# A change to a kernel

A Trainium2 kernel in raw Bass. Each change is traced through the code before it is run; then its result is given, and at the end why.

## The inputs

From the reference program:

~~~python
kernel_name = 'mk_sandwich_d1_jaxref_r8_7ae69b'
~~~

The reference program's inputs, by name, type and shape:

~~~text
L0_attn_x: float32 [2, 2048, 128]
L0_attn_qkv_w: float32 [128, 384]
L0_attn_qkv_b: float32 [384]
L0_attn_rq_w: float32 [128, 32]
L0_attn_rq_b: float32 [32]
L0_attn_rkv_w: float32 [128, 64]
L0_attn_rkv_b: float32 [64]
L0_attn_rout_w: float32 [32, 128]
L0_attn_rout_b: float32 [128]
L0_attn_out_w: float32 [128, 128]
L0_attn_out_b: float32 [128]
L0_attn_gl_w: float32 [8, 1]
L0_attn_gr_w: float32 [8, 1]
L0_ffn_W_router: float32 [128, 4]
L0_ffn_W1: float32 [4, 128, 512]
L0_ffn_b1: float32 [4, 512]
L0_ffn_Wo: float32 [512, 128]
L0_ffn_bo: float32 [128]
L0_ffn_ln_gamma: float32 [128]
L0_ffn_ln_beta: float32 [128]
~~~

## The kernel

This version passes the check below. Parts that the changes do not touch are left out, as marked.

~~~python
from contextlib import ExitStack
import concourse.bass as bass
from concourse import mybir
F32 = mybir.dt.float32
BF16 = mybir.dt.bfloat16
F32R = mybir.dt.float32r
ACT = mybir.ActivationFunctionType
ALU = mybir.AluOpType
AX = mybir.AxisListType
P = 128
B, S, D = 2, 2048, 128
T = B * S
NB = T // P
BB = S // P
H, HD = 16, 8
LH, LHD, LD = 4, 8, 32
NLAT = 64
LCH = S // NLAT
PC = P // LCH
E, I = 4, 512
IT = I // P
CH = 512
NCH = T // CH
CT = CH // P
RING = 8
# ... lines 26 to 33 stand in the diff
MROW = 96
KALL = MROW + 2
NEG = -float(2 ** 100)
SCALE = HD ** -0.5
VW = HD + 1
UN = H // 2
SELECTED = (0, 2, 3, 4, 6)
EPS = 1e-5
LN_EPS = 1e-12
class Step:
    def __init__(self, i, k, period, count):
        self.i, self.k, self.period, self.count = i, k, period, count
    def __add__(self, d):
        return Step(self.i, self.k + d, self.period, self.count)
    def __sub__(self, d):
        return self + (-d)
    def mod(self, m):
        return self.k % m
    def times(self, a, b=0):
        if isinstance(self.i, int):
            return a * (self.period * self.i + self.k) + b
        return self.i * (a * self.period) + (a * self.k + b)
    def over(self, m, a=1, b=0):
        whole = a * (self.k // m) + b
        return whole if isinstance(self.i, int) else self.i * (a * self.period // m) + whole
    @property
    def live(self):
        return not isinstance(self.i, int) or 0 <= self.period * self.i + self.k < self.count
LAG = 5
class Signal:
    def __init__(self, sem, owner, per=1):
        self.sem, self.owner, self.per, self.credit = sem, owner, per, LAG * per
    def after(self, step, k=None):
        k = self.per if k is None else k
        if isinstance(step.i, int) and step.times(1) >= step.count:
            step, k = Step(0, step.count - 1, step.period, step.count), self.per
        value = step.times(self.per, k + self.credit)
        return max(value, 0) if isinstance(value, int) else value
def stand(eng, passed):
    eng.sem_inc(passed, 1)
def keep_warm(nc, bank, filler, count):
    for _ in range(count):
        nc.tensor.matmul(bank, filler[:, 0:P], filler[:], start=True, stop=True)
def open_signals(eng, name, signals):
    for sig in signals:
        if sig.owner == name:
            eng.sem_inc(sig.sem, sig.credit)
class Held:
    def __init__(self, sb, sb_attend):
        self.of_ffn(sb)
        self.of_attend(sb_attend)
    def of_attend(self, sb):
        self.wout = sb("wout", [D, D])
# ... lines 87 to 106 stand in the diff
        self.wr = sb("wr", [D, E])
# ... lines 108 to 121 stand in the diff
        self.gamma = sb("gamma", [P, D])
        self.beta = sb("beta", [P, D])
class InputNorm:
    def __init__(self, nc, sb, sem, X, eps_col, mhalf):
        self.nc, self.X, self.eps_col, self.mhalf = nc, X, eps_col, mhalf
# ... lines 127 to 143 left out
    def deviations(self, pool, n):
# ... lines 145 to 149 left out
        self.nc.gpsimd.tensor_tensor(self.rstd[:, u], self.ve[:], self.mhalf[:], ALU.pow).then_inc(self.s_rs.sem, 1)
# ... lines 151 to 158 left out
def load_parts(sp, n, side, held, scratch, s_load):
    r = n.mod(RING)
    src, dst = bass.ds(n.times(P), LC * P), slice(r * P, (r + LC) * P)
    tile, order = ((held.qst, PARTS_Q), (held.kst, PARTS_K))[side]
    for row, part in enumerate(order):
# ... lines 164 to 174 stand in the diff
             c_ident, c_maskq, c_maskk, c_valid, c_heads, c_latrow, c_latcol, c_inpool, c_sel, c_third, c_prio, out):
    with ExitStack() as ctx:
        def sb(name, shape, dt=F32):
# ... lines 178 to 184 stand in the diff
        ident = sb("ident", [P, P])
        identb = sb("identb", [P, P], BF16)
        eps_col = sb("eps_col", [P, CT])
        eps12_col = sb("eps12_col", [P, CT])
# ... lines 189 to 224 stand in the diff
        def ps(name, shape, dt=F32):
            return ctx.enter_context(nc.psum_tensor(name, shape, dt))
        def sem(name):
            return ctx.enter_context(nc.semaphore(name))
        signals = []
# ... lines 230 to 236 stand in the diff
        wrout = sb("wrout", [LD, D])
        bq = sb("bq", [P, 1])
        bk = sb("bk", [P, 1])
        bv = sb("bv", [P, D])
        brq = sb("brq", [LD, 1])
        brk = sb("brk", [LD, 1])
        brv = sb("brv", [LD, 1])
        head_rows = sb("head_rows", [LD, LH])
        warm = sb("warm", [P, CT])
        stats = sb("stats", [P, 2, CT, 6])
        mv = sb("mv", [P, 2, CT, 2])
        var_eps = sb("var_eps", [P, 2, CT])
# ... lines 249 to 258 stand in the diff
        rvT = sb("rvT", [LD, B * NLAT])
        rv_bd = sb("rv_bd", [LD, B, LH, NLAT])
        psT = [ps(f"psT{u}", [P, CH]) for u in range(2)]
        psQ = ps("psQ", [P, CH])
        psK = ps("psK", [P, CH])
        psV = ps("psV", [P, CH])
        psR = ps("psR", [P, CH])
        psL = ps("psL", [P, CH])
        psW = ps("psW", [P, CH])
# ... lines 268 to 274 stand in the diff
        s_rstd = signal("s_rstd", "pool", 2)
        s_xn = signal("s_xn", "dve")
        s_xT = signal("s_xT", "pe")
# ... lines 278 to 286 left out
        s_vt = signal("s_vt", "dve")
# ... lines 288 to 291 left out
        s_clear_late = sem("s_clear_late")
        s_ones = sem("s_ones")
        s_prep = sem("s_prep")
        s_lat = sem("s_lat")
        s_latc = sem("s_latc")
# ... lines 297 to 313 left out
        def clear(eng, first, last, tiles=(), tokens=slice(0, RING * P), done=s_clear):
            for tile in tiles or (held.qst, held.kst):
                eng.memset(tile[:, first:last, tokens].bitcast(F32), 0.0).then_inc(done, 1)
        block = ctx.enter_context(nc.Block())
        @block.sync
        def _(sp):
            for u in range(2):
                sp.sem_inc(s_out[u], STORES)
            def load(c):
                u = c.mod(2)
                sp.dma_start(X[:, bass.ds(c.times(CT), CT), :],
                             x_dram[:, bass.ds(c.times(CT), CT), :]).then_inc(s_x[u], 16)
            for k in range(2):
                load(chunk(0, k))
            def store(c):
                u = c.mod(2)
                cols = bass.ds(c.times(CH), CH)
                for side, parts in enumerate((q_parts, k_parts)):
# ... lines 332 to 340 stand in the diff
            def emit(c):
                if (c + 4).live:
                    sp.wait_ge(s_stats.sem, s_stats.after(c + 2))
                    load(c + 4)
                if isinstance(c.i, int) and c.k < 0:
                    for dst, src in later[c.k + 2::2]:
                        sp.dma_start(dst, src).then_inc(s_later, 16)
                if c.live:
                    store(c)
                if isinstance(c.i, int) and c.k >= NCH - 4:
                    first_blocks(c.k - NCH + 4)
# ... lines 352 to 371 stand in the diff
            nc.vector.memset(filler[:], 1.0).then_inc(s_filler, 1)
# ... lines 373 to 379 stand in the diff
                u = c.mod(2)
                dve.wait_ge(s_x[u], c.over(2, 16, 16))
                dve.wait_ge(s_rstd.sem, s_rstd.after(c - 2))
                for t in range(CT):
                    nc.vector.bn_stats(stats[:, u, t, :], X[:, c.times(CT, t), :]).then_inc(s_stats.sem, 1)
# ... lines 385 to 388 left out
            def norm(c):
# ... lines 390 to 396 left out
            def evacuate(c):
                u = c.mod(2)
                for side, (bias, bank, ready) in enumerate(((bq, psQ, s_q), (bk, psK, s_k))):
                    dve.wait_ge(s_hi.sem, s_hi.after(c, side + 1))
                    dve.wait_ge(s_lo.sem, s_lo.after(c - 2, side + 1))
                    nc.vector.scalar_tensor_tensor(out=resid[:, u, side], in0=bank[:], scalar=bias[:, 0:1],
# ... lines 403 to 411 stand in the diff
                if (c + 2).live:
                    statistics(c + 2)
                if isinstance(c.i, int) and c.k == 0:
                    dve.wait_ge(s_w, all_weights)
                if c.live:
                    evacuate(c)
                if (c + 2).live:
                    norm(c + 2)
            schedule(dve, emit)
            nc.vector.tensor_copy(identb[:], ident[:]).then_inc(s_consts, 1)
            dve.wait_ge(s_pool.sem, s_pool.credit + NCH)
            nc.vector.tensor_scalar(pooled[:], psL[:, 2 * P:2 * P + B * NLAT], 1.0 / LCH, None, ALU.mult).then_inc(s_latc, 1)
            dve.wait_ge(s_later, 16 * len(later))
            dve.wait_ge(s_lat, 2)
            nc.vector.tensor_scalar(rkT[:], psL[0:LD, 0:B * NLAT], brk[:, 0:1], None,
                                    ALU.add).then_inc(s_latc, 1)
            nc.vector.tensor_scalar(rvT[:], psL[0:LD, P:P + B * NLAT], brv[:, 0:1], None,
                                    ALU.add).then_inc(s_latc, 1)
            dve.wait_ge(s_latc, 3)
            rows = head_rows[:].unsqueeze(2).broadcast_to([LD, LH, NLAT])
            def per_head(tile, b):
# ... lines 433 to 445 stand in the diff
            open_signals(pool, "pool", signals)
            pool.wait_ge(s_consts, 4)
            def deviations(c):
# ... lines 449 to 451 left out
                nc.gpsimd.tensor_tensor(var_eps[:, u], mv[:, u, :, 1], eps_col[:], ALU.add).then_inc(s_rstd.sem, 1)
                pool.wait_ge(s_rstd.sem, s_rstd.after(c, 1))
                nc.gpsimd.tensor_tensor(rstd[:, u], var_eps[:, u], mhalf[:], ALU.pow).then_inc(s_rstd.sem, 1)
            def low_parts(c):
                u = c.mod(2)
                for side in range(2):
                    pool.wait_ge(s_mid.sem, s_mid.after(c, side + 1))
# ... lines 459 to 461 left out
            def emit(c):
                if (c + 2).live:
                    deviations(c + 2)
                if c.live:
                    low_parts(c)
# ... lines 467 to 473 stand in the diff
                        clear(nc.gpsimd, *CLEARED[2], (tile,), slice(HALF, RING * P), s_clear_late)
            schedule(pool, emit)
        @block.scalar
        def _(act):
            open_signals(act, "act", signals)
            for dst, src in weights:
                act.dma_start(dst, src).then_inc(s_w, 16)
            act.wait_ge(s_consts, 3)
            nc.scalar.activation(warm[:], eps_col[:], ACT.Copy)
            act.wait_ge(s_w, all_weights)
            def transposed(c):
                u = c.mod(2)
                act.wait_ge(s_xT.sem, s_xT.after(c))
                nc.scalar.activation(xnT[:, u], psT[u][:], ACT.Copy).then_inc(s_xTc.sem, 1)
            def high_parts(c):
                u = c.mod(2)
                act.wait_ge(s_out[u], c.over(2, STORES, STORES))
# ... lines 491 to 494 left out
            def evacuate(c):
# ... lines 496 to 499 left out
                for side in range(2):
                    act.wait_ge(s_res.sem, s_res.after(c, side + 1))
                    nc.scalar.activation(split[:, u, side, 1], resid[:, u, side], ACT.Copy)\
                      .then_inc(s_mid.sem, 1)
            def emit(c):
                if c.live:
                    high_parts(c)
                if (c + 1).live:
                    transposed(c + 1)
                if c.live:
# ... lines 510 to 518 stand in the diff
            pe.wait_ge(s_filler, 1)
            keep_warm(nc, psW[:], filler, 35)
# ... lines 521 to 548 left out
            def emit(c):
                if c.live:
                    products(c)
                if (c + 1).live:
                    transpose(c + 1)
                if c.live:
                    more_products(c)
# ... lines 556 to 558 left out
            pe.wait_ge(s_latc, 1)
# ... lines 560 to 564 left out
            pe.wait_ge(s_latc, 3 + B)
            pe.wait_ge(s_rqs.sem, s_rqs.credit + NCH)
            for b in range(B):
                for g in range(2):
                    last = nc.tensor.matmul(psR[:, (2 * b + g) * D:(2 * b + g + 1) * D],
                                            rv_bd[:, b, 2 * g:2 * g + 2].rearrange("r h l -> r (h l)"),
# ... lines 571 to 577 stand in the diff
        def ps(name, shape, dt=F32):
            return ctx.enter_context(nc.psum_tensor(name, shape, dt))
        def sem(name):
            return ctx.enter_context(nc.semaphore(name))
        signals = []
        def signal(name, owner, per=1):
# ... lines 584 to 593 stand in the diff
        mrest = sb("mrest", [P, H])
        mT = sb("mT", [2 * H, 2, P], BF16)
        probs = sb("probs", [P, UN, 2 * 2 * P])
        pvs = sb("pvs", [P, 2, 4 * P])
        den = sb("den", [P, H])
# ... lines 599 to 622 left out
        psS = [ps(f"psS{u}", [P, 2, 2 * P]) for u in range(2)]
        psST = [ps(f"psST{u}", [P, 2, 2 * P]) for u in range(2)]
# ... lines 625 to 628 left out
        psLS = psA[:, 0:LH * NLAT]
# ... lines 630 to 632 left out
        psM = psB[0:2 * H, 3 * P:3 * P + P // 2].bitcast(BF16)
        s_consts = sem("s_consts2")
        s_pass_dve, s_pass_pe, s_pass_pool = sem("s_pass_dve2"), sem("s_pass_pe2"), sem("s_pass_pool2")
        s_mrow = [sem(f"s_mrow{u}") for u in range(2)]
# ... lines 637 to 643 stand in the diff
        s_max = signal("s_max", "dve", UN)
        s_neg = signal("s_neg", "pool", 3)
# ... lines 646 to 648 left out
        s_exp = signal("s_exp", "act", UN)
# ... lines 650 to 678 left out
        def step(i, k):
            return Step(i, k, RING, NB)
        def chunk(c):
            return Step(0, c, 2, NCH)
        def ring(n, count=1):
            return slice(n.mod(RING) * P, (n.mod(RING) + count) * P)
        FIRST, LAST = -2, NB + 2
        LOOP = 3
        W1_FROM = LOOP + (OCT - 1) * RING
        PREPARE = NB - 2
        def schedule(eng, emit):
            for s in range(FIRST, LAST + 1):
                emit(step(0, s))
# ... lines 692 to 716 stand in the diff
            open_signals(pe, "pe", signals)
            pe.wait_ge(s_consts, CONSTS)
            last_bank = psS[0][:].rearrange("p a k -> p (a k)")
            def scores(n, g):
                pe.wait_ge(s_max.sem, s_max.after(n, g + 1 - 2))
                bank = psS[g % 2]
                for a in range(2):
# ... lines 724 to 728 left out
                    else:
                        nc.tensor.matmul(bank[:, a, 0:P], q, kst[0:KPROD, h, ring(n - 1)], start=True, stop=True)
                        last = nc.tensor.matmul(bank[:, a, P:2 * P], q, kst[0:KPROD, h, ring(n)],
                                                start=True, stop=True)
                last.then_inc(s_S.sem, 1)
# ... lines 734 to 748 stand in the diff
                last.then_inc(s_ST.sem, 1)
            def values(n, G):
                pe.wait_ge(s_exp.sem, s_exp.after(n, 2 * G + 2))
                cleared = [k + 1 for k, unit in enumerate(SELECTED) if unit // 2 == G]
                if cleared:
# ... lines 754 to 767 stand in the diff
                    if (s + 2).live:
                        n = s + 2
                        if g == 0 and n.mod(LC) == 0:
                            pe.wait_ge(s_load[n.mod(RING) // LC], n.over(RING, 16 * LOADS, 16 * LOADS))
# ... lines 772 to 774 left out
                    if s.live:
                        if g == 0:
                            pe.wait_ge(s_mrow[s.mod(2)], s.over(2, 16, 16))
# ... lines 778 to 788 left out
                    if g == 2 and (s + 1).live:
# ... lines 790 to 792 left out
                        nc.tensor.transpose(psM, mparts[:, n.mod(2)].rearrange("p a h -> p (a h)"),
                                            identb[:]).then_inc(s_mT.sem, 1)
                    if g == 2 and (s - 1).live:
                        n = s - 1
                        pe.wait_ge(s_lpTc.sem, s_lpTc.after(n))
# ... lines 798 to 810 stand in the diff
                        nc.tensor.matmul(psLS, lat_row[:],
                                         window.unsqueeze(1).broadcast_to([PC, LH, NLAT]),
# ... lines 813 to 815 left out
                    if g == 3 and (s - 2).live:
# ... lines 817 to 822 left out
                        nc.tensor.transpose(psMix, mixed[:], ident[:]).then_inc(s_mixT.sem, 1)
# ... lines 824 to 842 left out
            keep_warm(nc, last_bank, filler, 11)
        @block.vector
        def _(dve):
            open_signals(dve, "dve", signals + norm.signals)
            nc.vector.memset(psPV[:], 0.0).then_inc(s_consts, 1)
# ... lines 848 to 863 stand in the diff
            def prepare(k):
                b1f, b1hi, b1mid, b1rest, b1rest2 = held.b1f, held.b1hi, held.b1mid, held.b1rest, held.b1rest2
                if k == 0:
                    dve.wait_ge(s_ffn, 16 * len(for_ffn))
# ... lines 868 to 893 left out
            def emit(s):
                for g, a in ((g, a) for g in range(UN) for a in range(2)):
# ... lines 896 to 958 left out
                    if (g, a) == (6, 0) and s.live:
# ... lines 960 to 962 left out
                        if s.mod(RING) == 0:
                            dve.wait_ge(s_lrs.sem, s_lrs.after(s))
                            nc.vector.tensor_scalar(lrs[:], lrs[:], valid[:, 1, bass.ds(s.over(RING), 1)],
                                                    None, ALU.mult).then_inc(s_lval, 1)
                    if (g, a) == (6, 1) and (s - 1).live:
                        n = s - 1
                        dve.wait_ge(s_gated.sem, s_gated.after(n))
                        nc.vector.tensor_reduce(z[:], gated[:], AX.X, ALU.add).then_inc(s_z.sem, 1)
# ... lines 971 to 978 left out
            schedule(dve, emit)
        @block.gpsimd
# ... lines 981 to 989 stand in the diff
                stand(pool, s_pass_pool)
                before, own = (probs[:, g].rearrange("p (a side q) -> p a side q", a=2, side=2)[:, :, side]
                               for side in range(2))
# ... lines 993 to 996 left out
            def emit(s):
# ... lines 998 to 1010 left out
                if (s - 3).live:
# ... lines 1012 to 1017 left out
                    nc.gpsimd.tensor_tensor(yrstd[:], yve[:], mhalf[:, 0:1], ALU.pow).then_inc(s_yrstd.sem, 1)
                if s.live:
                    select(s, SELECTED[0])
                if (s - 2).live:
# ... lines 1022 to 1029 left out
                    nc.gpsimd.tensor_tensor(gdiff[:].rearrange("p (h e) -> p h e", h=H),
                                            diff[:].rearrange("p (h e) -> p h e", h=H),
                                            gate[:, u].unsqueeze(2).broadcast_to([P, H, HD]),
                                            ALU.mult).then_inc(s_mix.sem, 1)
# ... lines 1034 to 1042 stand in the diff
                    select(s, SELECTED[3])
                if (s - 1).live:
                    n = s - 1
# ... lines 1046 to 1048 left out
                    nc.gpsimd.tensor_tensor(gated[:].rearrange("p h (a e) -> p a h e", a=2),
                                            both[:, n.mod(4)].rearrange("p a (h e) -> p a h e", h=H),
                                            glr[:].unsqueeze(2).broadcast_to([P, 2, H, HD]),
                                            ALU.mult).then_inc(s_gated.sem, 1)
# ... lines 1053 to 1057 left out
                if s.live:
                    pool.wait_ge(s_lrs.sem, s_lrs.after(s))
                    if s.mod(RING) == 0:
                        pool.wait_ge(s_lval, s.over(RING, 1, 1))
                    pool.wait_ge(s_lpT.sem, s_lpT.after(s - 1))
                    nc.gpsimd.tensor_tensor(lprob[:].rearrange("p (h l) -> p h l", h=LH), lexp[:],
                                            lrs[:].unsqueeze(2).broadcast_to([P, LH, NLAT]),
                                            ALU.mult).then_inc(s_lprob.sem, 1)
# ... lines 1066 to 1068 left out
        def _(act):
            open_signals(act, "act", signals)
            def emit(s):
                for g in range(UN):
# ... lines 1073 to 1080 stand in the diff
                        act.wait_ge(s_rem.sem, s_rem.after(n - 1))
                        nc.scalar.activation(lprobT[:].rearrange("p f q -> p (f q)"), psLP,
                                             ACT.Copy).then_inc(s_lpTc.sem, 1)
                    if g == 2 and (s + 1).live:
                        n = s + 1
                        act.wait_ge(s_mT.sem, s_mT.after(n))
                        nc.scalar.activation(mT[:, n.mod(2), :], psM, ACT.Copy).then_inc(s_mTc.sem, 1)
                    if g == 2 and (s - 1).live:
# ... lines 1089 to 1091 left out
                        nc.scalar.activation(pvs[:, n.mod(2)], psPV[:], ACT.Copy).then_inc(s_pvs.sem, 1)
# ... lines 1093 to 1117 left out
def ffn(nc, held, norm, ident, filler, eps_col, eps12_col, mhalf, X, out_dram):
    with ExitStack() as ctx:
        def sb(name, shape, dt=F32):
            return ctx.enter_context(nc.sbuf_tensor(name, shape, dt))
        def ps(name, shape, dt=F32):
            return ctx.enter_context(nc.psum_tensor(name, shape, dt))
        def sem(name):
            return ctx.enter_context(nc.semaphore(name))
# ... lines 1126 to 1129 left out
        wr, wo, b1p, sel, prio = held.wr, held.wo, held.b1p, held.sel, held.prio
# ... lines 1131 to 1159 left out
        psR = ps("fpsR", [P, CH])
# ... lines 1161 to 1165 left out
        s_out = [sem(f"s_store{u}") for u in range(2)]
# ... lines 1167 to 1186 left out
        s_rs3 = signal("s_rs3", "pool", 2)
        s_res = signal("s_fres", "dve", 2)
# ... lines 1189 to 1195 stand in the diff
        block = ctx.enter_context(nc.Block())
        @block.sync
        def _(sp):
            def emit(c):
                n = c - 2
                if n.live:
                    u = n.mod(2)
                    sp.wait_ge(s_res.sem, s_res.after(n))
                    sp.dma_start(out_dram[:, bass.ds(n.times(CT), CT), :], res[:, u]).then_inc(s_out[u], 16)
            for u in range(2):
                sp.sem_inc(s_out[u], 16)
            schedule(sp, emit)
            for u in range(2):
                sp.wait_ge(s_out[u], 16 + 16 * (NCH // 2))
        @block.tensor
        def _(pe):
# ... lines 1212 to 1230 left out
            def emit(c):
# ... lines 1232 to 1298 left out
        def _(dve):
# ... lines 1300 to 1332 left out
            def emit(c):
# ... lines 1334 to 1418 left out
        def _(pool):
# ... lines 1420 to 1425 left out
            def emit(c):
                if (c + 2).live and c.live:
                    norm.deviations(pool, c + 2)
                if (c + 1).live:
                    n = c + 1
                    u = n.mod(2)
                    pool.wait_ge(s_xf.sem, s_xf.after(n))
                    pool.wait_ge(s_y.sem, s_y.after(n - 2))
                    nc.gpsimd.tensor_tensor(XF[:, u], xf[:, u], bob[:].unsqueeze(1).broadcast_to([P, CT, D]),
                                            ALU.add).then_inc(s_XF.sem, 1)
                if (c - 2).live:
                    n = c - 2
                    pool.wait_ge(s_st3.sem, s_st3.after(n))
                    deviations(s_rs3, n, 1, mv3, eps_col, rstd3)
                if (c - 1).live:
                    n = c - 1
                    pool.wait_ge(s_st2.sem, s_st2.after(n))
                    deviations(s_rs2, n, 0, mv2, eps12_col, rstd2)
                if (c - 1).live and not last_chunk(c - 1):
                    n = c - 1
                    pool.wait_ge(s_y2.sem, s_y2.after(n))
                    nc.gpsimd.tensor_tensor(y3[:], y2[:], gamma[:].unsqueeze(1).broadcast_to([P, CT, D]),
                                            ALU.mult).then_inc(s_aff.sem, 1)
                    pool.wait_ge(s_aff.sem, s_aff.after(n, 1))
                    pool.wait_ge(s_res.sem, s_res.after(n - 2, 1))
                    nc.gpsimd.tensor_tensor(y4[:, n.mod(2)], y3[:], beta[:].unsqueeze(1).broadcast_to([P, CT, D]),
                                            ALU.add).then_inc(s_aff.sem, 1)
            schedule(pool, emit)
        @block.scalar
        def _(act):
# ... lines 1456 to 1461 left out
            def emit(c):
                n = c + 1
                if n.live:
                    u = n.mod(2)
                    act.wait_ge(s_xfT.sem, s_xfT.after(n))
                    act.wait_ge(s_xe.sem, s_xe.after(n - 2))
                    nc.scalar.activation(xfT[:, u], psT[:], ACT.Copy).then_inc(s_xfTc.sem, 1)
                    act.wait_ge(s_xfTc.sem, s_xfTc.after(n))
                    nc.scalar.activation(xfThi[:, u], xfT[:, u], ACT.Copy).then_inc(s_xfThi.sem, 1)
                if c.live:
                    gelu(c, 0)
                    gelu(c, 1)
                if n.live:
                    act.wait_ge(s_ohT.sem, s_ohT.after(n))
                    act.wait_ge(s_h.sem, s_h.after(n - 2))
                    nc.scalar.activation(onehotT[:, u], psO[0:3 * E, :], ACT.Copy).then_inc(s_ohTc.sem, 1)
                if c.live:
                    gelu(c, 2)
                    gelu(c, 3)
# ... lines 1481 to 1484 left out
def constants(np):
    i, j = np.arange(P)[:, None], np.arange(P)[None, :]
    own = np.where(j < i, 0.0, NEG)
    before = np.where((j >= i) & ~((i == 0) & (j == 0)), 0.0, NEG)
# ... lines 1489 to 1493 left out
    valid = np.ones((P, 2, OCT))
    for o in range(0, OCT, OCT // B):
        valid[0, 0, o] = 0
# ... lines 1497 to 1500 left out
    rows = np.arange(3 * E)
    sel = np.zeros((3 * E, E, P))
    sel[np.arange(E), np.arange(E)] = 1
    return {
# ... lines 1505 to 1514 left out
        "prio": np.tile(np.arange(E, 0, -1.0), (P, 1)),
# ... lines 1516 to 1533 left out
~~~

## The check

Each version is built for the chip and then run in the instruction-level simulator with its race detector on. The run must end, and the outputs must be finite and agree with the reference within bounds. A version can fail by a data race, a semaphore race, a deadlock, NaN or inf, wrong values, a read of memory that it has not written, or a refusal by the build. The simulator fills memory that was never written with NaN and refuses most reads of bytes that still belong to an earlier tile. The race detector takes semaphore waits and drains, with what follows from them, as order. Queue order serves between TensorE's matmuls and transposes, except in the row-tile case below; on another engine it does not order a compute instruction's write after an earlier compute instruction's read, whatever the distance. It also counts as data races, when nothing orders them, two engines on one PSUM bank and 32-partition quadrant, reads included; two matmuls from different row tiles of one tiling mode into one bank and quadrant; and two Pool instructions in which different Q7 cores both read or both write the same 16 partitions, the cores being counted from each operand's start partition. A wait on an engine's compute instruction covers its earlier compute instructions. Most reads of SBUF or PSUM bytes last written under another tensor's name are refused, padding included.

## Change 1, to the kernel above

~~~diff
--- before.py
+++ after.py
@@ -26,8 +26,8 @@
 OCT = NB // RING
 LATW = PC * (RING - 1) + NLAT
 LC = 2
-STORES = 16 * 4
-LOADS = 14
+STORES = 16 * 3
+LOADS = 13
 PARTS_Q = [0, 0, 0, 1, 1, 2]
 PARTS_K = [0, 1, 2, 0, 1, 0]
 KPROD = 68
@@ -87,20 +87,23 @@
         self.bout = sb("bout", [P, D])
         self.brout = sb("brout", [P, D])
         self.glr = sb("glr", [P, 2, HD])
-        self.maskq_tab = sb("maskq_tab", [P, OCT, 2 * P])
-        self.maskq = sb("maskq", [P, 2 * P])
-        self.maskq0 = sb("maskq0", [P, 2 * P])
-        self.maskk_f = sb("maskk_f", [P, OCT + 1, 2 * P])
-        self.maskk = sb("maskk", [P, OCT + 1, 2 * P], BF16)
+        self.maskq = sb("maskq", [P, 2, 2 * P])
+        self.maskk_f = sb("maskk_f", [P, 2 * P])
+        self.maskk = sb("maskk", [P, 2, P], BF16)
         self.valid = sb("valid", [P, 2, OCT])
         self.lat_row_f = sb("lat_row_f", [PC, P])
         self.lat_col_f = sb("lat_col_f", [PC, OCT, LATW])
         self.lat_row = sb("lat_row", [PC, P], BF16)
         self.lat_col = sb("lat_col", [PC, OCT, LATW], BF16)
-        self.w1 = sb("w1", [D, E, I])
+        early = sb("early", [P, 8 * CH])
+        self.split = early[:, 0:6 * CH].bitcast(BF16).rearrange("p (u s a t) -> p u s a t", u=2, s=2, a=3)
+        self.rqs = early[0:LD, 6 * CH:8 * CH].rearrange("p (u t) -> p u t", u=2)
+        self.w1 = early[:, 0:E * I].rearrange("p (e i) -> p e i", e=E)
+        self.sel_f = early[0:3 * E, E * I:E * I + E * P].rearrange("p (e q) -> p e q", e=E)
+        self.b1f = early[0:3 * E, E * I + E * P:E * I + E * P + I]
         self.qst = sb("qst", [P, H, RING * P], BF16)
         self.kst = sb("kst", [P, H, RING * P], BF16)
-        self.vst = sb("vst", [P, RING, H, VW])
+        self.vst = sb("vst", [P, NB, H, VW])
         self.rqT = sb("rqT", [LD, RING * P])
         self.ones = sb("ones", [2 * H, RING * P], BF16)
     def of_ffn(self, sb):
@@ -108,14 +111,12 @@
         self.w1hi = sb("w1hi", [D, E, I], F32R)
         self.w1lo = sb("w1lo", [D, E, I], F32R)
         self.wo = sb("wo", [P, IT, D])
-        self.b1f = sb("b1f", [3 * E, I])
         self.b1rest = sb("b1rest", [3 * E, I])
         self.b1rest2 = sb("b1rest2", [3 * E, I])
         self.b1hi = sb("b1hi", [3 * E, I], BF16)
         self.b1mid = sb("b1mid", [3 * E, I], BF16)
         self.b1p = sb("b1p", [3 * E, I], BF16)
         self.third = sb("third", [3 * E, 3])
-        self.sel_f = sb("sel_f", [3 * E, E, P])
         self.sel = sb("sel", [3 * E, E, P], BF16)
         self.prio = sb("prio", [P, E])
         self.bob = sb("bob", [P, D])
@@ -164,11 +165,9 @@
         sp.dma_start(tile[row * HD:(row + 1) * HD, :, dst],
                      scratch[side][part, :, src].rearrange("(h d) t -> d h t", d=HD)).then_inc(s_load[r // LC], 16)
 def load_rest(sp, n, held, scratch, s_load):
-    _, _, v_tok, rq_t = scratch
+    rq_t = scratch[2]
     r = n.mod(RING)
     src, dst = bass.ds(n.times(P), LC * P), slice(r * P, (r + LC) * P)
-    sp.dma_start(held.vst[:, r:r + LC].rearrange("p t h e -> p t (h e)"),
-                 v_tok[src, :].rearrange("(t p) n -> p t n", p=P)).then_inc(s_load[r // LC], 16)
     sp.dma_start(held.rqT[:, dst], rq_t[:, src]).then_inc(s_load[r // LC], 16)
 def sandwich(nc, x, qkv_w, qkv_b, rq_w, rq_b, rkv_w, rkv_b, rout_w, rout_b, out_w, out_b, gl_w, gr_w,
              W_router, W1, b1, Wo, bo, ln_gamma, ln_beta,
@@ -178,7 +177,6 @@
             return ctx.enter_context(nc.sbuf_tensor(name, shape, dt))
         q_parts = nc.dram_tensor("q_parts", [3, P, T], BF16, kind="Internal").ap()
         k_parts = nc.dram_tensor("k_parts", [3, P, T], BF16, kind="Internal").ap()
-        v_tok = nc.dram_tensor("v_tok", [T, H * VW], F32, kind="Internal").ap()
         rq_t = nc.dram_tensor("rq_t", [LD, T], F32, kind="Internal").ap()
         x_dram = x.rearrange("b (t p) d -> p (b t) d", p=P)
         out_dram = out.rearrange("b (t p) d -> p (b t) d", p=P)
@@ -189,36 +187,37 @@
         mhalf = sb("mhalf", [P, CT])
         filler = sb("filler", [P, CH], BF16)
         X = sb("X", [P, NB, D])
-        lat_k = sb("lat_k", [LD, OCT, LH * NLAT])
-        lat_v = sb("lat_v", [P, OCT, 2, D])
-        scratch = (q_parts, k_parts, v_tok, rq_t)
+        lat_k = sb("lat_k", [LD, B, LH * NLAT])
+        lat_v = sb("lat_v", [P, B, 2, D])
+        scratch = (q_parts, k_parts, rq_t)
         norm = InputNorm(nc, sb, lambda name: ctx.enter_context(nc.semaphore(name)), X, eps_col, mhalf)
         s_load = [ctx.enter_context(nc.semaphore(f"s_load{r}")) for r in range(RING // LC)]
+        s_out = [ctx.enter_context(nc.semaphore(f"s_out{u}")) for u in range(2)]
         until_attend = ctx.enter_context(ExitStack())
         held = Held(sb, lambda name, shape, dt=F32: until_attend.enter_context(nc.sbuf_tensor(name, shape, dt)))
         for_attend = [
-            (held.maskk_f[:], c_maskk), (held.lat_row_f[:], c_latrow), (held.lat_col_f[:], c_latcol),
-            (held.maskq_tab[:], c_maskq[:, 1:]), (held.maskq[:], c_maskq[:, 0]), (held.maskq0[:], c_maskq[:, 1]),
+            (held.maskk_f[:], c_maskk[:, 0]), (held.lat_row_f[:], c_latrow), (held.lat_col_f[:], c_latcol),
+            (held.maskq[:], c_maskq[:, 0:2]),
             (held.valid[:], c_valid), (held.wout[:], out_w), (held.bout[:], bcast_rows(out_b)),
             (held.brout[:], bcast_rows(rout_b)), (held.glr[:, 0], bcast_rows(gl_w.rearrange("d o -> (d o)"))),
             (held.glr[:, 1], bcast_rows(gr_w.rearrange("d o -> (d o)"))),
         ]
         for_ffn = [
             (held.b1f[0:E, :], b1), (held.b1f[E:2 * E, :], b1), (held.b1f[2 * E:3 * E, :], b1),
-            (held.third[:], c_third), (held.sel_f[:], c_sel), (held.prio[:], c_prio),
-            (held.wr[:], W_router), (held.w1[:], W1.rearrange("e d i -> d e i")),
+            (held.third[:], c_third), (held.sel_f, c_sel), (held.prio[:], c_prio),
+            (held.wr[:], W_router), (held.w1, W1.rearrange("e d i -> d e i")),
             (held.wo[:], Wo.rearrange("(j p) d -> p j d", p=P)), (held.bob[:], bcast_rows(bo)),
             (held.gamma[:], bcast_rows(ln_gamma)), (held.beta[:], bcast_rows(ln_beta)),
         ]
         project(nc, x_dram, qkv_w, qkv_b, rq_w, rq_b, rkv_w, rkv_b, rout_w, c_ident, c_inpool, c_heads, for_attend, held,
-                ident, identb, filler, eps_col, eps12_col, mhalf, X, lat_k, lat_v, scratch, s_load)
-        attend(nc, held, for_ffn, norm, ident, identb, filler, eps_col, mhalf, X, lat_k, lat_v, scratch, s_load)
+                ident, identb, filler, eps_col, eps12_col, mhalf, X, lat_k, lat_v, scratch, s_load, s_out)
+        attend(nc, held, for_ffn, norm, ident, identb, filler, eps_col, mhalf, X, lat_k, lat_v, scratch, s_load, s_out)
         until_attend.close()
         ffn(nc, held, norm, ident, filler, eps_col, eps12_col, mhalf, X, out_dram)
 def bcast_rows(ap):
     return ap.partition_broadcast(P)
 def project(nc, x_dram, qkv_w, qkv_b, rq_w, rq_b, rkv_w, rkv_b, rout_w, c_ident, c_inpool, c_heads, for_attend, held,
-            ident, identb, filler, eps_col, eps12_col, mhalf, X, lat_k, lat_v, scratch, s_load):
+            ident, identb, filler, eps_col, eps12_col, mhalf, X, lat_k, lat_v, scratch, s_load, s_out):
     with ExitStack() as ctx:
         def sb(name, shape, dt=F32):
             return ctx.enter_context(nc.sbuf_tensor(name, shape, dt))
@@ -230,7 +229,7 @@
         def signal(name, owner, per=1):
             signals.append(Signal(sem(name), owner, per))
             return signals[-1]
-        q_parts, k_parts, v_tok, rq_t = scratch
+        q_parts, k_parts, rq_t = scratch
         wqkv = sb("wqkv", [D, 3 * D])
         wrq = sb("wrq", [D, LD])
         wrkv = sb("wrkv", [D, 2 * LD])
@@ -249,10 +248,8 @@
         rstd = sb("rstd", [P, 2, CT])
         xn = sb("xn", [P, 2, CT, D])
         xnT = sb("xnT", [D, 2, CH])
-        split = sb("split", [P, 2, 2, 3, CH], BF16)
+        split, rqs = held.split, held.rqs
         resid = sb("resid", [P, 2, 2, CH])
-        vt = sb("vt", [P, 2, CT, H, VW])
-        rqs = sb("rqs", [LD, 2, CH])
         in_pool = sb("in_pool", [P, PC])
         pooled = sb("pooled", [D, B * NLAT])
         rkT = sb("rkT", [LD, B * NLAT])
@@ -268,7 +265,6 @@
         s_w = sem("s_w")
         s_filler = sem("s_filler")
         s_x = [sem(f"s_x{u}") for u in range(2)]
-        s_out = [sem(f"s_out{u}") for u in range(2)]
         s_consts = sem("s_consts")
         s_pass_dve, s_pass_sp = sem("s_pass_dve"), sem("s_pass_sp")
         s_stats = signal("s_stats", "dve", 2 * CT)
@@ -332,9 +328,6 @@
                     sp.wait_ge(s_lo.sem, s_lo.after(c, side + 1))
                     sp.dma_start(parts[:, :, cols].rearrange("a p t -> p a t"),
                                  split[:, u, side]).then_inc(s_out[u], 16)
-                sp.wait_ge(s_vt.sem, s_vt.after(c))
-                sp.dma_start(v_tok[cols, :].rearrange("(t p) n -> p t n", p=P),
-                             vt[:, u].rearrange("p t h e -> p t (h e)")).then_inc(s_out[u], 16)
                 sp.wait_ge(s_rqs.sem, s_rqs.after(c))
                 stand(sp, s_pass_sp)
                 sp.dma_start(rq_t[:, cols], rqs[:, u]).then_inc(s_out[u], 16)
@@ -352,20 +345,16 @@
             def first_blocks(k):
                 if k == 0:
                     sp.wait_ge(s_clear, 2 * len(CLEARED))
-                    for u in range(2):
-                        sp.wait_ge(s_out[u], STORES * 2)
+                    sp.wait_ge(s_out[0], STORES * 2)
+                    load_parts(sp, Step(0, 0, RING, NB), 0, held, scratch, s_load)
+                if k == 1:
+                    load_parts(sp, Step(0, 0, RING, NB), 1, held, scratch, s_load)
+                    load_rest(sp, Step(0, 0, RING, NB), held, scratch, s_load)
                 if k == 2:
-                    sp.wait_ge(s_clear_late, 2 + 1)
+                    sp.wait_ge(s_clear_late, 1 + 1)
                     sp.dma_start(held.kst[MROW:MROW + 2], held.ones[:]).then_inc(s_ones, 16)
-                if k % 2 == 0:
-                    load_parts(sp, Step(0, LC * (k // 2), RING, NB), 0, held, scratch, s_load)
-                else:
-                    load_parts(sp, Step(0, LC * (k // 2), RING, NB), 1, held, scratch, s_load)
-                    load_rest(sp, Step(0, LC * (k // 2), RING, NB), held, scratch, s_load)
             schedule(sp, emit)
             sp.wait_ge(s_ones, 16)
-            for u in range(2):
-                sp.wait_ge(s_out[u], STORES * (1 + NCH // 2))
         @block.vector
         def _(dve):
             open_signals(dve, "dve", signals)
@@ -373,7 +362,7 @@
             nc.vector.memset(eps_col[:], EPS).then_inc(s_consts, 1)
             nc.vector.memset(eps12_col[:], LN_EPS).then_inc(s_consts, 1)
             nc.vector.memset(mhalf[:], -0.5).then_inc(s_consts, 1)
-            nc.vector.memset(vt[:], 1.0).then_inc(s_consts, 1)
+            nc.vector.memset(held.vst[:, :, :, HD:VW], 1.0).then_inc(s_consts, 1)
             clear(nc.vector, *CLEARED[0])
             dve.wait_ge(s_consts, 4)
             def statistics(c):
@@ -403,9 +392,8 @@
                                                    in1=split[:, u, side, 0], op0=ALU.add,
                                                    op1=ALU.subtract).then_inc(s_res.sem, 1)
                 dve.wait_ge(s_v.sem, s_v.after(c))
-                dve.wait_ge(s_out[u], c.over(2, STORES, STORES))
                 nc.vector.tensor_tensor(
-                    vt[:, u, :, :, 0:HD], psV[:].rearrange("p (t h e) -> p t h e", t=CT, h=H),
+                    held.vst[:, c.times(CT):c.times(CT, CT), :, 0:HD], psV[:].rearrange("p (t h e) -> p t h e", t=CT, h=H),
                     bv[:].rearrange("p (h e) -> p h e", h=H).unsqueeze(1).broadcast_to([P, CT, H, HD]),
                     ALU.add).then_inc(s_vt.sem, 1)
             def emit(c):
@@ -433,13 +421,12 @@
                 return tile[:, b * NLAT:(b + 1) * NLAT].unsqueeze(1).broadcast_to([LD, LH, NLAT])
             for b in range(B):
                 nc.vector.tensor_tensor(rv_bd[:, b], per_head(rvT, b), rows, ALU.mult).then_inc(s_latc, 1)
-            for o in range(OCT):
-                nc.vector.tensor_tensor(lat_k[:, o].rearrange("r (h l) -> r h l", h=LH),
-                                        per_head(rkT, o * B // OCT), rows, ALU.mult).then_inc(s_latc, 1)
+            for b in range(B):
+                nc.vector.tensor_tensor(lat_k[:, b].rearrange("r (h l) -> r h l", h=LH),
+                                        per_head(rkT, b), rows, ALU.mult).then_inc(s_latc, 1)
             dve.wait_ge(s_lat, 3)
-            for o in range(OCT):
-                b = o * B // OCT
-                nc.vector.tensor_copy(lat_v[:, o], psR[:].rearrange("p (b g d) -> p b g d", b=B, g=2)[:, b])\
+            for b in range(B):
+                nc.vector.tensor_copy(lat_v[:, b], psR[:].rearrange("p (b g d) -> p b g d", b=B, g=2)[:, b])\
                   .then_inc(s_latc, 1)
         @block.gpsimd
         def _(pool):
@@ -467,7 +454,6 @@
                 if isinstance(c.i, int) and c.k == -1:
                     clear(nc.gpsimd, *CLEARED[2], tokens=slice(0, HALF))
                 if isinstance(c.i, int) and c.k == -2:
-                    nc.gpsimd.memset(held.vst[:, RING - 1], 0.0).then_inc(s_clear_late, 1)
                     nc.gpsimd.memset(held.ones[:], 1.0).then_inc(s_clear_late, 1)
                 for step, tile in ((NCH - 4, held.kst), (NCH - 3, held.qst)):
                     if isinstance(c.i, int) and c.k == step:
@@ -510,9 +496,9 @@
                     evacuate(c)
             schedule(act, emit)
             act.wait_ge(s_later, 16 * len(later))
-            for dst, src in ((held.maskk, held.maskk_f), (held.lat_row, held.lat_row_f),
-                             (held.lat_col, held.lat_col_f)):
-                nc.scalar.activation(dst[:], src[:], ACT.Copy).then_inc(s_prep, 1)
+            for dst, src in ((held.maskk[:].rearrange("p s q -> p (s q)"), held.maskk_f), (held.lat_row[:], held.lat_row_f),
+                             (held.lat_col[:], held.lat_col_f)):
+                nc.scalar.activation(dst, src[:], ACT.Copy).then_inc(s_prep, 1)
         @block.tensor
         def _(pe):
             open_signals(pe, "pe", signals)
@@ -571,7 +557,7 @@
                                             wrout[:], start=True, stop=True)
             last.then_inc(s_lat, 1)
             keep_warm(nc, psW[:], filler, 25)
-def attend(nc, held, for_ffn, norm, ident, identb, filler, eps_col, mhalf, X, lat_k, lat_v, scratch, s_load):
+def attend(nc, held, for_ffn, norm, ident, identb, filler, eps_col, mhalf, X, lat_k, lat_v, scratch, s_load, s_out):
     with ExitStack() as ctx:
         def sb(name, shape, dt=F32):
             return ctx.enter_context(nc.sbuf_tensor(name, shape, dt))
@@ -584,10 +570,10 @@
             signals.append(Signal(sem(name), owner, per))
             return signals[-1]
         wout, bout, brout, glr = held.wout, held.bout, held.brout, held.glr
-        maskq_tab, maskq, maskq0, maskk, valid = held.maskq_tab, held.maskq, held.maskq0, held.maskk, held.valid
+        maskq, maskk, valid = held.maskq, held.maskk, held.valid
         lat_row, lat_col = held.lat_row, held.lat_col
         qst, kst, vst, rqT = held.qst, held.kst, held.vst, held.rqT
-        added = sb("added", [P, H, 2 * P], BF16)
+        added = sb("added", [P, 4, 2 * P], BF16)
         rowmax = sb("rowmax", [P, 2, H])
         minus1 = sb("minus1", [P, H])
         mparts = sb("mparts", [P, 2, 2, H], BF16)
@@ -637,7 +623,6 @@
         s_b1 = sem("s_b1")
         s_w1hi = sem("s_w1hi")
         s_ffn = sem("s_ffn")
-        s_fill = sem("s_fill")
         s_first = sem("s_first")
         s_lval = sem("s_lval")
         s_S = signal("s_S", "pe", UN)
@@ -692,25 +677,30 @@
         block = ctx.enter_context(nc.Block())
         @block.sync
         def _(sp):
-            third = step(0, 2 * LC)
-            load_parts(sp, third, 0, held, scratch, s_load)
-            load_parts(sp, third, 1, held, scratch, s_load)
-            load_rest(sp, third, held, scratch, s_load)
+            def load(n):
+                c = n.k // CT
+                sp.wait_ge(s_out[c % 2], STORES * (2 + c // 2))
+                load_parts(sp, n, 0, held, scratch, s_load)
+                load_parts(sp, n, 1, held, scratch, s_load)
+                load_rest(sp, n, held, scratch, s_load)
+            load(step(0, LC))
             def emit(s):
                 n = s + 1
                 if n.live:
                     sp.wait_ge(s_mTc.sem, s_mTc.after(n))
                     sp.dma_start(qst[MROW:MROW + 2, :, ring(n)], mT[:, n.mod(2), :])\
                       .then_inc(s_mrow[n.mod(2)], 16)
-                if isinstance(s.i, int) and 0 <= s.k < LOOP:
+                if s.k == -1:
+                    load(step(0, 2 * LC))
+                if 0 <= s.k < LOOP:
+                    for u in range(2):
+                        sp.wait_ge(s_out[u], STORES * (1 + NCH // 2))
                     for dst, src in for_ffn[s.k::LOOP]:
                         sp.dma_start(dst, src).then_inc(s_ffn, 16)
                 n = s + 5
                 if n.mod(LC) == 0 and n.live and (s - 1).live:
                     sp.wait_ge(s_pv.sem, s_pv.after(s - 1))
-                    load_parts(sp, n, 0, held, scratch, s_load)
-                    load_parts(sp, n, 1, held, scratch, s_load)
-                    load_rest(sp, n, held, scratch, s_load)
+                    load(n)
             schedule(sp, emit)
         @block.tensor
         def _(pe):
@@ -734,15 +724,15 @@
             def scores_t(n, g):
                 pe.wait_ge(s_exp.sem, s_exp.after(n, g + 1 - 2))
                 bank = psST[g % 2]
-                masked = n.mod(RING) == 0 or g not in SELECTED
+                sides = (0, 1) if n.mod(BB) else (1,)
+                masked = sides == (1,) or g not in SELECTED
                 if masked:
-                    which = n.over(RING, 1, 1) if n.mod(RING) == 0 else 0
-                    nc.tensor.matmul(bank[:], identb[:],
-                                     maskk[:, which, :].unsqueeze(1).broadcast_to([P, 2, 2 * P]),
+                    nc.tensor.matmul(bank[:].rearrange("p a (s q) -> p a s q", s=2)[:, :, sides[0]:2], identb[:],
+                                     maskk[:, sides[0]:2].unsqueeze(1).broadcast_to([P, 2, len(sides), P]),
                                      start=True, stop=False)
                 for a in range(2):
                     h = 2 * g + a
-                    for side in range(2):
+                    for side in sides:
                         last = nc.tensor.matmul(bank[:, a, side * P:(side + 1) * P],
                                                 kst[0:KALL, h, ring(n - 1 + side)], qst[0:KALL, h, ring(n)],
                                                 start=not masked, stop=(not masked or (a == 1 and side == 1)))
@@ -754,14 +744,15 @@
                     pe.wait_ge(s_sel.sem, s_sel.after(n, cleared[-1]))
                 if G == 0:
                     pe.wait_ge(s_pvs.sem, s_pvs.after(n - 1))
-                for side in range(2):
+                sides = (0, 1) if n.mod(BB) else (1,)
+                for side in sides:
                     for t in range(4):
                         unit, a = 2 * G + t // 2, t % 2
                         last = nc.tensor.matmul(
                             psPV[32 * t:32 * t + VW, G * P:(G + 1) * P],
-                            vst[:, (n - 1 + side).mod(RING), 4 * G + t, :],
+                            vst[:, n.k - 1 + side, 4 * G + t, :],
                             probs[:, unit, (2 * a + side) * P:(2 * a + side + 1) * P],
-                            start=(side == 0), stop=(side == 1), skip_group_check=True)
+                            start=(side == sides[0]), stop=(side == 1), skip_group_check=True)
                 last.then_inc(s_pv.sem, 1)
             def emit(s):
                 for g in range(UN):
@@ -798,13 +789,13 @@
                         pe.wait_ge(s_y.sem, s_y.after(n - 2))
                         for f in range(2):
                             last = nc.tensor.matmul(psRem, lprobT[:, f, :],
-                                                    lat_v[:, n.over(RING), f, :],
+                                                    lat_v[:, n.k // BB, f, :],
                                                     start=(f == 0), stop=(f == 1))
                         last.then_inc(s_rem.sem, 1)
                     if g == 2 and s.live:
                         pe.wait_ge(s_lexp.sem, s_lexp.after(s - 1))
                         stand(pe, s_pass_pe)
-                        nc.tensor.matmul(psLS, rqT[:, ring(s)], lat_k[:, s.over(RING), :],
+                        nc.tensor.matmul(psLS, rqT[:, ring(s)], lat_k[:, s.k // BB, :],
                                          start=True, stop=False)
                         first = PC * (RING - 1 - s.mod(RING))
                         window = lat_col[:, s.over(RING), first:first + NLAT]
@@ -848,16 +839,14 @@
             nc.vector.memset(minus1[:], -1.0).then_inc(s_consts, 1)
             dve.wait_ge(s_consts, CONSTS)
             def maximum(n, g, a):
-                mask = maskq if n.mod(RING) else maskq0
+                mask = maskq[:, 0 if n.mod(BB) else 1]
                 if a == 0:
                     dve.wait_ge(s_S.sem, s_S.after(n, g + 1))
                     if g == 0:
                         dve.wait_ge(s_neg.sem, s_neg.after(n - 2))
-                        if n.mod(RING) == 0:
-                            dve.wait_ge(s_fill, n.over(RING, 1, 1))
                     stand(dve, s_pass_dve)
                 h = 2 * g + a
-                taken = nc.vector.tensor_tensor_reduce(added[:, h], psS[g % 2][:, a], mask[:], 1.0, NEG * 4,
+                taken = nc.vector.tensor_tensor_reduce(added[:, 2 * (g % 2) + a], psS[g % 2][:, a], mask, 1.0, NEG * 4,
                                                        ALU.add, ALU.max, rowmax[:, n.mod(2), h:h + 1])
                 if a == 1:
                     taken.then_inc(s_max.sem, 1)
@@ -981,9 +970,8 @@
         def _(pool):
             open_signals(pool, "pool", signals + norm.signals)
             pool.wait_ge(s_consts, CONSTS)
-            pool.sem_inc(s_fill, 1)
             def select(n, g):
-                if n.mod(RING) == 0:
+                if n.mod(BB) == 0:
                     pool.sem_inc(s_sel.sem, 1)
                     return
                 pool.wait_ge(s_exp.sem, s_exp.after(n, g + 1))
@@ -1034,9 +1022,6 @@
                     pool.wait_ge(s_mix.sem, s_mix.after(n, 2))
                     pool.wait_ge(s_mixT.sem, s_mixT.after(n - 1))
                     nc.gpsimd.tensor_tensor(mixed[:], gdiff[:], rem, ALU.add).then_inc(s_mix.sem, 1)
-                if (s + 3).mod(RING) == 0 and (s + 3).live:
-                    nc.gpsimd.tensor_copy(maskq0[:], maskq_tab[:, (s + 3).over(RING), :])\
-                      .then_inc(s_fill, 1)
                 if s.live:
                     select(s, SELECTED[1])
                     select(s, SELECTED[2])
@@ -1073,8 +1058,13 @@
                     if s.live:
                         act.wait_ge(s_ST.sem, s_ST.after(s, g + 1))
                         act.wait_ge(s_pv.sem, s_pv.after(s - 1, g // 2 + 1))
-                        nc.scalar.activation(probs[:, g], psST[g % 2][:].rearrange("p a c -> p (a c)"), ACT.Exp,
-                                             scale=SCALE).then_inc(s_exp.sem, 1)
+                        if s.mod(BB):
+                            nc.scalar.activation(probs[:, g], psST[g % 2][:].rearrange("p a c -> p (a c)"), ACT.Exp,
+                                                 scale=SCALE).then_inc(s_exp.sem, 1)
+                        else:
+                            nc.scalar.activation(probs[:, g].rearrange("p (a c) -> p a c", a=2)[:, :, P:2 * P],
+                                                 psST[g % 2][:, :, P:2 * P], ACT.Exp,
+                                                 scale=SCALE).then_inc(s_exp.sem, 1)
                     if g == 0 and (s - 1).live:
                         n = s - 1
                         act.wait_ge(s_lpT.sem, s_lpT.after(n))
@@ -1189,7 +1179,12 @@
         def step(i, k):
             return Step(i, k, 2, NCH)
         def schedule(eng, emit):
-            for c in range(-1, NCH + 2):
+            for c in range(-1, 2):
+                emit(step(0, c))
+            with eng.Fori(0, (NCH - 4) // 2) as i:
+                for k in range(2, 4):
+                    emit(step(i, k))
+            for c in range(NCH - 2, NCH + 2):
                 emit(step(0, c))
         def last_chunk(n):
             return isinstance(n.i, int) and n.k == NCH - 1
~~~

### Trace

1. Hunks in order.
- `STORES` 64→48, `LOADS` 14→13: the `v_tok` store and load go.
- `Held.of_attend`: one `maskq` in place of `maskq_tab`, `maskq` and `maskq0`, smaller `maskk`; new `early` [128, 4096] f32 holds `split` (columns 0:3072), `rqs` (3072:4096), `w1` (0:2048), `sel_f` (2048:2560), `b1f` (2560:3072); `vst` grows to 32 blocks.
- `of_ffn`, `load_rest`, `sandwich`: separate `b1f`, `sel_f`, `v_tok` dropped; `lat_k`, `lat_v` per batch; `s_out` shared by `project` and `attend`.
- `project`: `first_blocks` loads only blocks 0 and 1; the final `s_out` waits go; `vst` is written directly; the `s_out` wait in `evacuate` and the memset of `vst[:, RING - 1]` go.
- `attend`: `added` has 4 slots; `s_fill` goes; `load(n)` waits on `s_out`; `scores_t`, `values`, `select` and the Exp skip side 0 when `n.mod(BB) == 0`.
- `ffn`: `schedule` gains `eng.Fori(0, 2)`.

2. DMA counts. `store` keeps two part stores and the `rq_t` store: 3 × 16 = 48 = `STORES`. A load group is 6 + 6 part DMAs and one `rqT` DMA: 13 = `LOADS`. `s_clear_late` loses one memset; before step `NCH - 4` only `ones` increments it, then the `kst` clear (on the printed order), so `1 + 1` matches the old `2 + 1`.

3. `s_out` values. Each starts at 48. After chunk c on parity u the count is 48 × (2 + c // 2). `first_blocks(0)` waits `s_out[0] >= 96`: chunk 0, tokens 0:512; blocks 0 and 1 need tokens 0:256. It runs at step 4, after the stores of chunks 2 and 4 were issued. Can 96 be met by mixed increments? `high_parts` waits `s_out[u] >= c.over(2, STORES, STORES)`, 96 for chunk 2, before the split that gates chunk 2's store, so chunk 0's 48 increments come first. In `attend`, `load(2)`: c = 0, 96. `load(4)`, `load(6)`: c = 1, `s_out[1] >= 96`. `load(30)`: c = 7, 48 × 5 = 240, the final count. Every value waited for is a chunk boundary with the same chain behind it.

4. Stores in flight at the end of `project`. The last stores read `split` and `rqs`, now in `early`, which lives until `until_attend.close()`. The first overwrite is `for_ffn` into `w1`, `sel_f`, `b1f`, preceded at steps 0 to 2 by `sp.wait_ge(s_out[u], STORES * (1 + NCH // 2))` = 240 on both. All three views carry the name `early` and are DMA-written before `dve.wait_ge(s_ffn, ...)` in `prepare`. If `sel_f`, `b1f` or `w1` were read in `ffn`, after the close, the bytes would be released; `w1` already belonged to `of_attend`, the printed `ffn` line names `wr, wo, b1p, sel, prio`, and `prepare` takes `held.b1f`. The reader of `sel_f` is left out.

5. Load schedule. Blocks 0, 1 load in `project`, 2, 3 before the schedule, 4, 5 at s = −1, and 6 onward at n = s + 5 with s − 1 live (s = 1 gives 6). PE waits for block 2 at s = 0 and block 4 at s = 2; neither load depends on those steps. At s = −1, sync first waits `s_mTc` for block 0, which needs only `s_load[0]`. No cycle appears. `load(2)` and `load(4)` write ring columns whose clears finish in `project`, before the Block ends. The `s_mrow` DMA writes rows 96:98, the loads rows 0:48.

6. `vst`. The memset writes column 8 of each head; `evacuate` writes columns 0:8 of blocks `c.times(CT):c.times(CT, CT)`, that is 4c:4c+4, once each, so the removed `s_out` wait guarded a reuse that no longer exists. `values` reads `n.k - 1 + side`: n = 0 reads block 0 only, n = 1 reads 0 and 1, n = 16 reads 16, n = 31 reads 30 and 31. All written in `project`.

7. `scores_t` with `sides == (1,)`. The mask matmul writes `bank[:, :, 1:2]` from `maskk[:, 1:2]`, shape [128, 2, 1, 128], with `start=True`. The Trainium skill, PSUM — Partial Sum Buffer, says that this clears the written-bits of the whole bank and sets those of the columns addressed; the two score matmuls then add onto exactly those columns. The Exp reads `[:, :, P:2 * P]` only, and `values` reads probs columns `(2 * a + 1) * P`. No unwritten side-0 byte is read; `select` returns early. At n = 8 and 24 the ordinary path with `select` now runs, right for a block inside a batch. Mask values need table 0 to be the ordinary mask and, for `maskq`, table 1 the batch-start mask; the old code used `maskq` from index 0, `which = 0` for ordinary blocks and index 1 for block 0. The own half of table 0 serving at a batch start fits `own` in `constants`; the table lines are left out.

8. `added` reuse. Slot `2 * (g % 2) + a` is rewritten two units later: (g = 0, a = 0) and (g = 2, a = 0) both write slot 0. Is this write after write ordered? Unit g waits `s_S.after(n, g + 1)`, and `scores(n, g)` waited `s_max.after(n, g + 1 - 2)`, incremented by the a = 1 instruction of unit g − 2, which covers its a = 0. Across blocks, g = 0 waits value 8n − 1 plus credit, unit 6 of block n − 1, slots 0 and 1. That chain closes it. The removed `s_fill` wait guarded only `maskq0`, now a constant loaded under `s_later`.

9. `lat_k`, `lat_v` indexed by `k // 16` equal the old `o * B // OCT` copies. PE waits `s_latc >= 3 + B` = 5: three scalars and two `rv_bd` products, unchanged.

10. The `ffn` loop. Steps −1, 0, 1, then i = 0, 1 with k = 2, 3 give 2 to 5, then 6 to 9: the same eleven steps. In the loop `live` is always true; c + 2 reaches 7 and c − 2 is at least 0, all inside 0..7. `last_chunk(c - 1)` is false, correct for c − 1 ≤ 4. `n.mod(2)` is static with period 2. `times` gives `i * (a * 2) + a * k + b`; the store of n = c − 2 at i = 1, k = 1 addresses block 12, chunk 3. The clamp in `after` applies to steps ≥ 8, which the loop reaches only with an offset of +3; the printed waits use at most `n = c + 1`. `Step` and `last_chunk` carry `isinstance(self.i, int)` branches for this form. Most PE and DVE bodies are left out, as are `gelu` and `norm.deviations`; any use of `c.k` or of `X[:, c.times(...)]` with a register there cannot be traced.

11. SBUF. Growth per partition: `vst` +13,824 B, `early` 16,384 B against `w1` 8,192, `split` 12,288, `rqs` 4,096, `sel_f` and `b1f` 4,096. Masks, `vt`, `lat_k`, `lat_v` and `added` shrink by over 25 KiB. The total falls.

12. No printed line gives a fault. The riskiest new access is the `for_ffn` DMA into `early` over `split` while `project`'s last stores may still run; `sp.wait_ge(s_out[u], STORES * (1 + NCH // 2))` should close it. The remaining risk lies in the unseen `ffn` bodies under `Fori`, in stores outliving the first Block, and in the four-dimensional broadcast operand of the mask matmul. The forecast is a pass.

Verdict before the run: it passes the check (chance of passing: 66 in 100).

### Result

The version passed the check.

## Why change 1 passed

A near version read memory that it had not written, or went out of bounds:

~~~text
RuntimeError: Attempt to read data for psum tensor psST0 (id: 11) accessed memory that's potentially conflicting with
  - psQ (line 225, 
~~~

From that version to this one:

~~~diff
--- before.py
+++ after.py
@@ -1059,6 +1059,11 @@
                         act.wait_ge(s_ST.sem, s_ST.after(s, g + 1))
                         act.wait_ge(s_pv.sem, s_pv.after(s - 1, g // 2 + 1))
-                        nc.scalar.activation(probs[:, g], psST[g % 2][:].rearrange("p a c -> p (a c)"), ACT.Exp,
-                                             scale=SCALE).then_inc(s_exp.sem, 1)
+                        if s.mod(BB):
+                            nc.scalar.activation(probs[:, g], psST[g % 2][:].rearrange("p a c -> p (a c)"), ACT.Exp,
+                                                 scale=SCALE).then_inc(s_exp.sem, 1)
+                        else:
+                            nc.scalar.activation(probs[:, g].rearrange("p (a c) -> p a c", a=2)[:, :, P:2 * P],
+                                                 psST[g % 2][:, :, P:2 * P], ACT.Exp,
+                                                 scale=SCALE).then_inc(s_exp.sem, 1)
                     if g == 0 and (s - 1).live:
                         n = s - 1
~~~

The weakest place was the block that opens a batch. With `sides = (0, 1) if n.mod(BB) else (1,)`, `scores_t` at n = 0 writes only columns `P:2 * P` of each `a` half of `psST[g % 2]`: the mask matmul targets `[:, :, sides[0]:2]`, the score matmuls loop over `sides`. Columns `0:P` are then not yet written under the name `psST0`.

The near version kept the Exp over the whole bank, `psST[g % 2][:].rearrange("p a c -> p (a c)")`. Its first read, at s = 0, g = 0, took those columns, and the message names the tensor: `psST0` "potentially conflicting with" `psQ`, a PSUM tensor of `project`. The rule comes from the check and the message: most reads of bytes last written under another tensor's name are refused, and this one was. In the original kernel the same Exp line was safe because the mask matmul wrote all of `bank[:]` at block 0.

The `else` branch of `if s.mod(BB):` reads `psST[g % 2][:, :, P:2 * P]` only, exactly what was written. On a chip the wide read would likely put stale values only into side-0 columns of `probs`, which `values` skips for that block (not run).

The trace in hindsight. Step 7 decided it: "The Exp reads `[:, :, P:2 * P]` only". Step 12 ranked the DMA into `early` as riskiest instead; the near version failed at the Exp.

Step 3 holds: `high_parts` waits for 96 before chunk 2's split, and 240 needs no chain, being the total.

Step 10 holds at "at i = 1, k = 1 addresses block 12": for `n.k` = 1, 8 + 4 = 12, with c at k = 3.

Step 11 is false at "shrink by over 25 KiB": the masks give 10,240 B, `vt` 4,608, `lat_k` and `lat_v` 4,096 and `added` 6,144, in all 25,088 B or 24.5 KiB. The total still falls.

Steps 2, 4, 7, 10 rested on left-out lines; the pass settles them for the simulator.

To carry over. When a change narrows the columns that matmuls write into a PSUM tensor for some blocks, check that every reader of that tensor is narrowed under the same condition, above all on the first trip, when the other columns still belong to an earlier tensor.
